# A change to a kernel

A Trainium2 kernel in Tile for eight cores. Each change is traced through the code before it is run; then its result is given, and at the end why.

## The inputs

From the reference program:

~~~python
kernel_name = 'mk_decoder_preln_d1_seqx_r8_6a9439'
~~~

The reference program's inputs, by name, type and shape, before any split over the cores:

~~~text
x: bfloat16 [4, 256, 128]
ctx_1024: bfloat16 [4, 64, 128]
L0_attn_w_qkv: bfloat16 [128, 384]
L0_attn_ln_w: bfloat16 [128]
L0_attn_w_proj: bfloat16 [128, 128]
L0_xattn_ln_gamma: bfloat16 [128]
L0_xattn_ln_beta: bfloat16 [128]
L0_xattn_w_q: bfloat16 [128, 1024]
L0_xattn_w_kv: bfloat16 [128, 2048]
L0_xattn_w_out: bfloat16 [1024, 128]
L0_xattn_b_out: bfloat16 [128]
L0_xattn_gate: bfloat16 [1]
L0_ffn_router_w: bfloat16 [16, 128]
L0_ffn_bias: bfloat16 [16]
L0_ffn_gate_w: bfloat16 [16, 128, 128]
L0_ffn_up_w: bfloat16 [16, 128, 128]
L0_ffn_down_w: bfloat16 [16, 128, 128]
L0_ffn_sh_gate_w: bfloat16 [128, 256]
L0_ffn_sh_up_w: bfloat16 [128, 256]
L0_ffn_sh_down_w: bfloat16 [256, 128]
~~~

## The kernel

This version passes the check below.

~~~python
import ml_dtypes
import numpy as np
import concourse.bass as bass
import concourse.tile as tile
from concourse import mybir
from concourse.libnrt import PhysicalAddress, logical_to_physical_core_id
from concourse.replica_groups import get_dma_mask_from_physical
DP = ("core_a", "core_b", "hbm")
F32 = mybir.dt.float32
F32R = mybir.dt.float32r
F16 = mybir.dt.float16
BF = mybir.dt.bfloat16
I32 = mybir.dt.int32
ALU = mybir.AluOpType
ACT = mybir.ActivationFunctionType
AX = mybir.AxisListType
def input_shard_spec():
    return {
        "x": (("core_a", "core_b"), "hbm", None),
        "ctx_1024": (("core_a", "core_b"), None, None),
    }
def _consts():
    p = np.arange(128)
    pos = p % 16 * 2 + p % 32 // 16
    mask_t = np.where(pos[:, None] > pos[None, :32], -1e30, 0.0)
    mask_s = np.where(pos[None, :32] > pos[:, None], -1e30, 0.0)
    ones_bd = (p[:, None] // 32 == (np.arange(128)[None, :] // 8) % 4).astype(np.float64)
    blk2 = (p[:, None] // 64 == np.arange(2)[None, :]).astype(np.float64)
    c = np.concatenate([mask_t, mask_s, ones_bd, blk2], axis=1)
    return np.ascontiguousarray(c.astype(ml_dtypes.bfloat16))
def kernel(tc: tile.TileContext, ins: dict, outs: list) -> None:
    nc = tc.nc
    sp = nc.sync
    P = 128
    cst = nc.inline_tensor(_consts(), name="kconsts")
    low = nc.inline_tensor(
        np.ascontiguousarray(np.broadcast_to(np.r_[-2.0 - np.arange(16) * 2.0**-19, 3e38], (128, 17)).astype(np.float32)), name="klow"
    )
    with tc.sbuf_pool(name="sb", bufs=1) as sb, tc.psum_pool(name="ps", bufs=1) as ps:
        def st(shape, dt, name):
            return sb.tile(list(shape), dt, name=name)
        def bank(i, shape, dt, name):
            return ps.tile(list(shape), dt, name=name, tag="b%d" % i)
        mine = st([P, 128], BF, "mine")
        near = st([P, 2, 2, 128], BF, "near")
        far = st([P, 2, 2, 128], BF, "far")
        ET = mybir.EngineType
        with tc.manual_schedule(engines={ET.PE, ET.DVE, ET.Activation, ET.Pool, ET.SP}):
            _body(tc, nc, ins, st, bank, cst, low, mine, (near, far))
        with tc.collective(replica_groups=[list(range(8))], shared_outs=[near[:], far[:]], sems=2) as cc:
            for arm in tc.SwitchCoreId([ET.Pool], n=128):
                r = arm.logical % 8
                phys = [logical_to_physical_core_id(arm.logical - r + k, arm.node_id_4) for k in range(8)]
                masks = [get_dma_mask_from_physical(k, phys[0]) for k in phys]
                to = PhysicalAddress.from_phys(phys[0], node_id=arm.node_id_4)
                land, sem = (near, cc.sems[0]) if r < 4 else (far, cc.sems[1])
                pieces = []
                for g in range(4):
                    for i in range(2):
                        o = 32 * g + 16 * i
                        d = 64 * (r % 2) + 16 * g
                        dst = bass.Dst(land[d:d + 16, r // 2 % 2, i, :], rid=to.rid, pnc=to.pnc, write_sem=sem.sem)
                        pieces.append(([bass.Src(mine[o:o + 16, :])], [dst]))
                cc.remote_dma_fused([bass.RemoteDMATransfer(dma_engine_mask=masks[r], pieces=pieces)])
                if r == 0:
                    for h, t in ((0, near), (1, far)):
                        cc.wait_inc(cc.sems[h], sum(bin(m).count("1") for m in masks[4 * h:4 * h + 4]), acquire=[t[:]])
        rows = outs[0][:, :, :].flatten_outer_dims().rearrange("(h s p i) f -> h p s (i f)", h=2, s=2, i=2)
        sp.dma_start(out=rows[0], in_=near[:].rearrange("p s i f -> p s (i f)"))
        sp.dma_start(out=rows[1], in_=far[:].rearrange("p s i f -> p s (i f)"))
def _body(tc, nc, ins, st, bank, cst, low, mine, landing):
    P = 128
    pe, act, dve, pool, sp = nc.tensor, nc.scalar, nc.vector, nc.gpsimd, nc.sync
    x_sb = st([P, 128], BF, "x_sb")
    wqkv = st([P, 384], BF, "wqkv")
    ctx = st([64, 128], BF, "ctx")
    cs_t = st([P, 194], BF, "cs_t")
    lnw = st([P, 128], BF, "lnw")
    wkv = st([P, 2048], BF, "wkv")
    wq2 = st([P, 1024], BF, "wq2")
    wp = st([P, 128], BF, "wp")
    wo2 = st([P, 8, 128], BF, "wo2")
    gb = st([P, 2], BF, "gb")
    gate = st([P, 1], BF, "gate")
    bo = st([P, 1], BF, "bo")
    rw = st([16, 128], BF, "rw")
    rbias = st([P, 16], BF, "rbias")
    masked = st([P, 17], F32, "masked")
    gw = st([P, 18, 128], BF, "gw")
    uw = st([P, 18, 128], BF, "uw")
    dw = st([P, 18, 128], BF, "dw")
    sp.dma_start(out=x_sb[:], in_=ins["x"][:, :, :].flatten_outer_dims())
    act.dma_start(out=wqkv[:], in_=ins["L0_attn_w_qkv"][:, :])
    sp.dma_start(out=ctx[:], in_=ins["ctx_1024"][:, :, :].flatten_outer_dims())
    act.dma_start(out=lnw[:], in_=ins["L0_attn_ln_w"][:].unsqueeze(0).broadcast_to([P, 128]))
    sp.dma_start(out=cs_t[:], in_=cst[:, :])
    sp.dma_start(out=wkv[:], in_=ins["L0_xattn_w_kv"][:, :])
    sp.dma_start(out=wq2[:], in_=ins["L0_xattn_w_q"][:, :])
    sp.dma_start(out=wp[:], in_=ins["L0_attn_w_proj"][:, :])
    sp.dma_start(out=wo2[:], in_=ins["L0_xattn_w_out"][:, :].rearrange("(j p) n -> p j n", p=128))
    sp.dma_start(out=bo[:], in_=ins["L0_xattn_b_out"][:].unsqueeze(1))
    sp.dma_start(out=gw[:, 16:18, :], in_=ins["L0_ffn_sh_gate_w"][:, :].rearrange("d (s f) -> d s f", s=2))
    sp.dma_start(out=uw[:, 16:18, :], in_=ins["L0_ffn_sh_up_w"][:, :].rearrange("d (s f) -> d s f", s=2))
    sp.dma_start(out=gw[:, 0:16, :], in_=ins["L0_ffn_gate_w"][:, :, :].rearrange("e d f -> d e f"))
    sp.dma_start(out=uw[:, 0:16, :], in_=ins["L0_ffn_up_w"][:, :, :].rearrange("e d f -> d e f"))
    sp.dma_start(out=dw[:, 16:18, :], in_=ins["L0_ffn_sh_down_w"][:, :].rearrange("(s f) d -> f s d", s=2))
    sp.dma_start(out=dw[:, 0:16, :], in_=ins["L0_ffn_down_w"][:, :, :].rearrange("e f d -> f e d"))
    ident_t = st([P, 128], BF, "ident")
    id16_t = st([P, 128], F16, "id16")
    onesf = st([P, 128], BF, "onesf")
    kh = st([P, 4, 136], F16, "kh")
    kl = st([P, 4, 136], F16, "kl")
    vh = st([P, 128], F16, "vh")
    sel = st([P, 4, 4, 32], F16, "sel")
    qh = st([P, 4, 160], F16, "qh")
    ql = st([P, 4, 160], F16, "ql")
    dve.memset(onesf[:], 1.0)
    pool.affine_select(
        out=ident_t[:], in_=onesf[:], pattern=[[-1, 128]], compare_op=ALU.is_equal, fill=0.0, base=0, channel_multiplier=1
    )
    pool.tensor_copy(id16_t[:], ident_t[:])
    ident, id16, ones = ident_t[:], id16_t[:], onesf[:]
    c5 = st([P, 4], F32, "c5")
    dve.memset(c5[:, 1:2], 1e-10)
    dve.memset(c5[:, 2:3], -0.5)
    perm = st([P, 128], BF, "perm")
    dve.tensor_copy(
        perm[:].rearrange("p (g i q) -> p g i q", g=4, i=2), ident.rearrange("p (g q i) -> p g i q", g=4, i=2)
    )
    for t in (kh, qh, kl, ql):
        dve.memset(t[:].rearrange("p a x -> p (a x)").bitcast(F32), 0.0)
    dve.tensor_copy(sel[:], id16_t[:].rearrange("p (g k) -> p g k", k=32).unsqueeze(2).broadcast_to([P, 4, 4, 32]))
    pool.dma_start(out=rw[:], in_=ins["L0_ffn_router_w"][:, :])
    pool.dma_start(out=gate[:], in_=ins["L0_xattn_gate"][:].unsqueeze(0).broadcast_to([P, 1]))
    pool.dma_start(out=gb[:, 0:1], in_=ins["L0_xattn_ln_gamma"][:].unsqueeze(1))
    pool.dma_start(out=gb[:, 1:2], in_=ins["L0_xattn_ln_beta"][:].unsqueeze(1))
    w2 = st([P, 128], F32, "w2")
    pool.tensor_tensor(out=w2[:], in0=lnw[:], in1=lnw[:], op=ALU.mult)
    pool.dma_start(out=rbias[:], in_=ins["L0_ffn_bias"][:].unsqueeze(0).broadcast_to([P, 16]))
    mask_t = cs_t[:, 0:32]
    mask_s = cs_t[:, 32:64]
    ones_bd = cs_t[:, 64:192]
    blk2 = cs_t[:, 192:194]
    act.preload_act_table_set("natural_log_exp_and_others")
    def kview(t):
        return t[:, :, 0:128].rearrange("p a (r e) -> p a r e", e=32)[:, :, :, 0:8]
    def qview(t):
        return t[:, :, 0:32]
    def kflat(t, a):
        return t[:].rearrange("p a x -> p (a x)")[:, a * 128:(a + 1) * 128]
    fill_rhs = ones.unsqueeze(1).broadcast_to([P, 2, 128])
    wcount = [0]
    def warm(n, b, m=128):
        t = bank(b, [P, 256], F32, "warm%d" % wcount[0])
        wcount[0] += 1
        for k in range(n):
            pe.matmul(t[0:m, :], ones[:, 0:m], fill_rhs, start=True, stop=True)
    warm(8, 7)
    xT_ps = bank(0, [P, 128], BF, "xT_ps")
    pe.transpose(xT_ps[:], x_sb[:], perm[:])
    xp = bank(3, [P, 128], F32, "xp")
    pe.matmul(xp[:], perm[:], x_sb[:], start=True, stop=True)
    warm(1, 7)
    xT = st([P, 128], BF, "xT")
    dve.tensor_copy(xT[:], xT_ps[:])
    cs_ps, csb, qkv = {}, {}, {}
    for c, o, cb, qb in (("k", 128, 2, 1), ("q", 0, 4, 5), ("v", 256, 6, 0)):
        cs_t2 = bank(cb, [P, 128], F32, "cs_" + c)
        qkv_t = bank(qb, [P, 128], F32, "qkv_" + c)
        cs_ps[c], qkv[c] = cs_t2, qkv_t
        pe.matmul(cs_t2[:], ones, wqkv[:, o:o + 128], start=True, stop=True)
        pe.matmul(qkv_t[:], xT[:], wqkv[:, o:o + 128], start=True, stop=True)
        csb[c] = st([P, 128], F32, "csb_" + c)
        act.copy(csb[c][:], cs_t2[:])
    cT_ps = bank(2, [P, 64], BF, "cT_ps")
    pe.transpose(cT_ps[:], ctx[:], ident[0:64, 0:64])
    cT = st([P, 64], BF, "cT")
    ST = [bank(3, [P, 256], F32, "STa"), bank(7, [P, 256], F32, "STb")]
    for t in ST:
        pe.matmul(t[:], ident, mask_t.unsqueeze(1).broadcast_to([P, 8, 32]), start=True, stop=False)
    warm(4, 4)
    stt = st([P, 6], F32, "stt")
    mv = st([P, 2], F32, "mv")
    nmu = st([P, 1], F32, "nmu")
    epsp = st([P, 1], F32, "epsp")
    kc = st([P, 128], F32, "kc")
    qc = st([P, 128], F32, "qc")
    vc = st([P, 128], F32, "vc")
    ss = st([P, 2], F32, "ss")
    ssq = st([P, 1], F32, "ssq")
    junk = st([P, 2, 128], F32, "junk")
    dve.bn_stats(stt[:], xp[:])
    dve.bn_aggr(mv[:], stt[:])
    dve.tensor_scalar(out=nmu[:], in0=mv[:, 0:1], scalar1=-1.0, scalar2=None, op0=ALU.mult)
    dve.tensor_scalar(out=epsp[:], in0=mv[:, 1:2], scalar1=1e-5, scalar2=1e-6, op0=ALU.add, op1=ALU.mult)
    dve.tensor_scalar(out=ss[:, 1:2], in0=mv[:, 1:2], scalar1=1e-5, scalar2=128.0 * (1.0 - 1e-6), op0=ALU.add, op1=ALU.mult)
    def center(dst, c):
        if c == "v":
            dve.scalar_tensor_tensor(out=dst[:], in0=csb[c][:], scalar=nmu[:], in1=qkv[c][:], op0=ALU.mult, op1=ALU.add)
        else:
            dve.scalar_tensor_tensor(
                out=dst[:], in0=csb[c][:], scalar=mv[:, 0:1], in1=qkv[c][:], op0=ALU.mult, op1=ALU.subtract
            )
    lnk = st([P, 2], F32, "lnk")
    lnq = st([P, 1], F32, "lnq")
    rk = st([P, 2], F32, "rk")
    rq = st([P, 1], F32, "rq")
    center(kc, "k")
    act.activation(out=junk[:, 1, :], in_=kc[:], func=ACT.Square, accum_out=ss[:, 0:1])
    center(qc, "q")
    dve.scalar_tensor_tensor(out=junk[:, 0, :], in0=qc[:], scalar=1.0, in1=qc[:], op0=ALU.mult, op1=ALU.mult, accum_out=ssq[:])
    act.activation(out=lnk[:], in_=ss[:], func=ACT.Ln, bias=epsp[:], scale=1.0 / 128)
    act.activation(out=lnq[:], in_=ssq[:], func=ACT.Ln, bias=epsp[:], scale=1.0 / 128)
    act.activation(out=rk[:], in_=lnk[:], func=ACT.Exp, scale=-0.5)
    act.activation(out=rq[:], in_=lnq[:], func=ACT.Exp, scale=-0.5)
    kw = st([P, 128], F32, "kw")
    center(vc, "v")
    dve.scalar_tensor_tensor(out=kw[:], in0=kc[:], scalar=float(8.0**-0.5), in1=w2[:], op0=ALU.mult, op1=ALU.mult)
    kr = "p (r a d) -> p a r d"
    qr = "p (r e) -> p r e"
    kw_v = kw[:].rearrange(kr, r=4, a=4)
    dve.tensor_scalar(out=kview(kh), in0=kw_v, scalar1=rk[:, 0:1], scalar2=None, op0=ALU.mult)
    act.activation(out=qview(qh), in_=qc[:].rearrange(qr, r=4), func=ACT.Copy, scale=rq[:])
    act.activation(out=vh[:], in_=vc[:], func=ACT.Copy, scale=rk[:, 1:2])
    kn = st([P, 128], F32, "kn")
    qn = st([P, 128], F32, "qn")
    dve.tensor_scalar(out=kn[:], in0=kw[:], scalar1=rk[:, 0:1], scalar2=None, op0=ALU.mult)
    dve.tensor_copy(cT[:], cT_ps[:])
    dve.tensor_tensor(out=kview(kl), in0=kn[:].rearrange(kr, r=4, a=4), in1=kview(kh), op=ALU.subtract)
    pool.tensor_tensor(out=qn[:], in0=qc[:], in1=rq[:].broadcast_to([P, 128]), op=ALU.mult)
    pool.tensor_tensor(out=qview(ql), in0=qn[:].rearrange(qr, r=4), in1=qview(qh), op=ALU.subtract)
    pool.dma_start(out=masked[:], in_=low[:, :])
    def gv(t):
        return t[:].rearrange("p g (a k) -> p a g k", k=32)
    def pv(t, o):
        return t[:, o:o + 4, :].rearrange("p a (g k) -> p a g k", k=32)
    S = [bank(1, [P, 256], F32, "Sa"), None]
    thk_ps = bank(0, [P, 4, 128], F16, "thk_ps")
    tlk_ps = bank(2, [P, 4, 128], F16, "tlk_ps")
    kTh = st([P, 4, 128], F16, "kTh")
    qTh = st([P, 4, 128], F16, "qTh")
    kTl = st([P, 4, 128], F16, "kTl")
    qTl = st([P, 4, 128], F16, "qTl")
    mask_s8 = mask_s.unsqueeze(1).broadcast_to([P, 8, 32])
    pe.matmul(S[0][:], ident, mask_s8, start=True, stop=False)
    thq_ps = bank(4, [P, 4, 128], F16, "thq_ps")
    def transpose4(dst, src):
        for a in range(4):
            pe.transpose(dst[:, a, :], kflat(src, a), id16)
    transpose4(thk_ps, kh)
    transpose4(thq_ps, qh)
    k2_ps = bank(5, [P, 8, 64], F32, "k2_ps")
    def k2_mm(lo, hi):
        for j in range(lo, hi):
            pe.matmul(k2_ps[:, j, :], wkv[:, 128 * j:128 * j + 128], cT[:], start=True, stop=True)
    k2_mm(0, 2)
    transpose4(tlk_ps, kl)
    tlq_ps = bank(6, [P, 4, 128], F16, "tlq_ps")
    transpose4(tlq_ps, ql)
    K2 = 5
    k2 = st([P, 8, 64], F16, "k2")
    v2 = st([P, 8, 64], F16, "v2")
    tg = st([P, 2], F32, "tg")
    bt = st([P, 1], F16, "bt")
    wsum = st([P, 1], F32, "wsum")
    wpc = st([P, 128], F16, "wpc")
    dve.tensor_copy(gv(kTh), pv(thk_ps, 0))
    dve.tensor_copy(gv(qTh), pv(thq_ps, 0))
    act.activation(out=tg[:, 0:1], in_=gate[:], func=ACT.Exp, scale=2.0)
    act.copy(gv(kTl), pv(tlk_ps, 0))
    dve.tensor_copy(gv(qTl), pv(tlq_ps, 0))
    S[1] = bank(0, [P, 256], F32, "Sb")
    pe.matmul(S[1][:], ident, mask_s8, start=True, stop=False)
    k2_mm(2, K2)
    act.activation(out=k2[:, 0:K2, :], in_=k2_ps[:, 0:K2, :], func=ACT.Copy, scale=0.125)
    def gcols(g):
        return slice(128 * (g % 2), 128 * (g % 2) + 128)
    def mm32(out, g, lhsT, rhs, stop):
        for a in range(4):
            o = slice(32 * a, 32 * a + 32)
            pe.matmul(out[o, gcols(g)], lhsT[:, g, o], rhs[:, g, :], start=False, stop=stop)
    for g in range(4):
        mm32(S[g // 2], g, qTh, kTh, g % 2 == 1)
    for kt, qt in ((kTh, qTh), (kTl, qTh), (kTh, qTl)):
        for g in range(4):
            mm32(ST[g // 2], g, kt, qt, False)
    act.activation(out=junk[:, 0, :], in_=wp[:], func=ACT.Copy, scale=-1.0 / 128, accum_out=wsum[:])
    act.activation(out=wpc[:], in_=wp[:], func=ACT.Identity, bias=wsum[:])
    vbh = st([P, 4, 128], F16, "vbh")
    vbh_ps = [bank(4, [P, 2, 128], F32, "vbh_ps0"), bank(2, [P, 2, 128], F32, "vbh_ps1")]
    def vbh_mm(i):
        for g in range(2):
            for a in range(4):
                pe.matmul(vbh_ps[i][32 * a:32 * a + 32, g, :], sel[:, 2 * i + g, a, :], vh[:], start=True, stop=True)
    def vbh_mask(i):
        dve.tensor_tensor(
            out=vbh[:, 2 * i:2 * i + 2, :], in0=vbh_ps[i][:], in1=ones_bd.unsqueeze(1).broadcast_to([P, 2, 128]), op=ALU.mult
        )
    nm = [st([P, 8], BF, "nm%d" % i) for i in range(2)]
    PT = [st([P, 2, 128], F16, "PT%d" % i) for i in range(2)]
    for i in range(2):
        dve.tensor_reduce(nm[i][:], S[i][:].rearrange("p (g k) -> p g k", k=32), axis=AX.X, op=ALU.max, negate=True)
        for g in range(2):
            for a in range(4):
                pe.matmul(
                    ST[i][32 * a:32 * a + 32, gcols(g)],
                    nm[i][:, 4 * g + a:4 * g + a + 1].broadcast_to([P, 32]),
                    ident,
                    start=False,
                    stop=(g == 1),
                )
        act.activation(out=PT[i][:].rearrange("p g c -> p (g c)"), in_=ST[i][:], func=ACT.Exp)
        if i == 0:
            vbh_mm(0)
        else:
            for j in range(K2, 8):
                for a in range(4):
                    o = 128 * j + 32 * a
                    pe.matmul(k2_ps[32 * a:32 * a + 32, j, :], wkv[:, o:o + 32], cT[:], start=True, stop=True)
            act.activation(out=k2[:, K2:8, :], in_=k2_ps[:, K2:8, :], func=ACT.Copy, scale=0.125)
    vbh_mm(1)
    wqT_ps = bank(1, [P, 4, 128], BF, "wqT_ps")
    wqT2_ps = bank(6, [P, 4, 128], BF, "wqT2_ps")
    wqT = st([P, 8, 128], BF, "wqT")
    def wq_t(lo, hi):
        for j in range(lo, hi):
            pe.transpose((wqT_ps, wqT2_ps)[j // 4][:, j % 4, :], wq2[:, 128 * j:128 * j + 128], ident)
    L_ps = [bank(0, [P, 64], F32, "L_ps0"), bank(4, [P, 64], F32, "L_ps1")]
    lnL = st([P, 128], F32, "lnL")
    rL = st([P, 128], F32, "rL")
    def l_mm(i):
        for r in range(4):
            pe.matmul(
                L_ps[i][32 * r:32 * r + 32, :],
                ones_bd[:, 32 * r:32 * r + 32],
                PT[i][:, :, 32 * r:32 * r + 32],
                start=True,
                stop=True,
            )
        act.activation(out=lnL[:, 64 * i:64 * i + 64], in_=L_ps[i][:], func=ACT.Ln)
    wq_t(0, 2)
    l_mm(0)
    l_mm(1)
    wq_t(2, 4)
    for i in range(2):
        act.activation(out=rL[:, 64 * i:64 * i + 64], in_=lnL[:, 64 * i:64 * i + 64], func=ACT.Exp, scale=-1.0)
    dve.tensor_scalar(out=tg[:, 0:1], in0=tg[:, 0:1], scalar1=1.0, scalar2=None, op0=ALU.add)
    dve.reciprocal(tg[:, 1:2], tg[:, 0:1])
    vbh_mask(0)
    dve.tensor_scalar(out=tg[:, 0:1], in0=tg[:, 1:2], scalar1=-2.0, scalar2=1.0, op0=ALU.mult, op1=ALU.add)
    vbh_mask(1)
    dve.tensor_copy(wqT[:, 0:4, :], wqT_ps[:])
    yT = bank(3, [P, 128], F32, "yT")
    for g in range(4):
        for r in range(4):
            o = yT[32 * r:32 * r + 32, 32 * g:32 * g + 32]
            pe.matmul(o, vbh[:, g, 32 * r:32 * r + 32], PT[g // 2][:, g % 2, 32 * r:32 * r + 32], start=True, stop=True)
    x1t = bank(5, [P, 128], F32, "x1")
    x1 = x1t[:]
    pe.matmul(x1, perm[:], x_sb[:], start=True, stop=False, skip_group_check=True)
    wq_t(4, 8)
    v2_ps = bank(7, [P, 8, 64], F32, "v2_ps")
    for j in range(8):
        pe.matmul(v2_ps[:, j, :], wkv[:, 1024 + 128 * j:1024 + 128 * j + 128], cT[:], start=True, stop=True)
    idr = st([P, 128], F32R, "idr")
    pool.tensor_copy(idr[:], ident)
    cm = st([P, 128], BF, "cm")
    pool.tensor_scalar(out=cm[:], in0=ident, scalar1=-1.0 / 128, scalar2=None, op0=ALU.add)
    gbf = st([P, 2], F32, "gbf")
    pool.tensor_copy(gbf[:], gb[:])
    beta = st([P, 1], F16, "beta")
    pool.tensor_copy(beta[:], gb[:, 1:2])
    gs = st([P, 8], F32, "gs")
    pool.memset(gs[:, 4:8], -3e38)
    s63 = st([P, 9], F32, "s6c")
    pool.memset(s63[:, 6:8], 0.0)
    pool.memset(s63[:, 8:9], 128.0 * 1e-5)
    th1 = st([P, 17], F32, "th1")
    pool.memset(th1[:, 16:17], 2e-20)
    for t in landing:
        pool.memset(t[:].rearrange("p s i f -> p (s i f)").bitcast(F32), 0.0)
    yn = st([P, 128], F16, "yn")
    dve.tensor_tensor(out=yn[:], in0=yT[:], in1=rL[:], op=ALU.mult)
    dve.tensor_copy(wqT[:, 4:8, :], wqT2_ps[:])
    G = st([P, 2, 512], F16, "G")
    U = st([P, 2, 4, 128], F16, "U")
    gps = [bank(2, [P, 8, 64], F32, "gp0"), bank(0, [P, 8, 64], F32, "gp1")]
    def g_mm(hf):
        for j in range(4 * hf, 4 * hf + 4):
            for par in range(2):
                pe.matmul(
                    gps[par][:, j, :], wqT[64 * par:64 * par + 64, j, :], k2[64 * par:64 * par + 64, j, :], start=True, stop=True
                )
    x1T_t = bank(3, [P, 144], F32, "x1T")
    x1T = x1T_t[:, 0:128]
    pe.matmul(x1T, cm[:], xT[:], start=True, stop=False, skip_group_check=True)
    pe.matmul(x1T, wpc[:], yn[:], start=False, stop=True, skip_group_check=True)
    pe.matmul(x1, yn[:], wp[:], start=False, stop=True, skip_group_check=True)
    xg = st([P, 128], F32, "xg")
    rwT_ps = bank(1, [P, 16], BF, "rwT_ps")
    pe.transpose(rwT_ps[:], rw[:], ident[0:16, 0:16])
    rwT = st([P, 16], BF, "rwT")
    g_mm(0)
    g_mm(1)
    seen = st([P, 12], F32, "seen")
    touched = [0]
    def touch(src):
        i = touched[0]
        touched[0] += 1
        dve.tensor_copy(seen[:, i:i + 1], src)
    def layer_stats(src, tag):
        s6 = st([P, 6], F32, "s6" + tag)
        m2 = st([P, 2], F32, "m2" + tag)
        dve.bn_stats(s6[:], src)
        dve.bn_aggr(m2[:], s6[:])
        return m2
    pool.tensor_scalar(out=bt[:], in0=bo[:], scalar1=tg[:, 0:1], scalar2=None, op0=ALU.mult)
    sq = st([P, 128], BF, "sq")
    var_ps = bank(4, [P, 128], F32, "var_ps")
    rB2 = st([P, 128], F32, "rB2")
    ln2 = st([P, 128], F32, "ln2")
    act.activation(out=sq[:], in_=x1T, func=ACT.Square)
    act.activation(out=xg[:], in_=x1T, func=ACT.Copy, scale=gbf[:, 0:1])
    act.activation(out=rwT[:], in_=rwT_ps[:], func=ACT.Copy, scale=0.5)
    pe.matmul(var_ps[:], ones, sq[:], start=True, stop=True)
    dve.tensor_copy(v2[:], v2_ps[:])
    ups = [bank(6, [P, 4, 128], F32, "up0"), bank(7, [P, 4, 128], F32, "up1")]
    for par in range(2):
        for j in range(8):
            h2 = j % 2
            pe.matmul(
                ups[par][64 * h2:64 * h2 + 64, j // 2, :],
                v2[64 * par:64 * par + 64, j, :],
                wo2[64 * par:64 * par + 64, j, :],
                start=True,
                stop=True,
            )
    dve.tensor_copy(G[:, 0, :], gps[0][:].rearrange("p j k -> p (j k)"))
    act.activation(out=ln2[:], in_=var_ps[:], func=ACT.Ln, bias=c5[:, 1:2], scale=(1.0 + 1e-5) / 128)
    act.activation(out=rB2[:], in_=ln2[:], func=ACT.Exp, scale=-0.5)
    act.copy(G[:, 1, :], gps[1][:].rearrange("p j k -> p (j k)"))
    xnT = st([P, 128], F16, "xnT")
    dve.tensor_tensor(out=xnT[:], in0=rB2[:], in1=xg[:], op=ALU.mult)
    mv2 = layer_stats(x1, "b")
    xnB = st([P, 128], F16, "xnB")
    act.activation(out=xnB[:], in_=xnT[:], func=ACT.Identity, bias=gbf[:, 1:2])
    act.activation(out=U[:, 0, :, :], in_=ups[0][:], func=ACT.Copy, scale=tg[:, 0:1])
    S2a = [bank(1, [P, 256], F32, "S2a0"), bank(0, [P, 256], F32, "S2a1")]
    bias2 = st([P, 4, 2, 4], F32, "bias2")
    bias2v = bias2[:].rearrange("p g d e -> p g (d e)")
    for d in range(2):
        pool.tensor_scalar(
            out=bias2[:, :, d, :], in0=rbias[:].rearrange("p (g e) -> p g e", e=4), scalar1=2.0, scalar2=1.0, op0=ALU.mult, op1=ALU.add
        )
    ST2 = [None] * 4
    def st2_bank(q, b):
        t = bank(b, [P, 2, 128], F32, "ST2_%d" % q)
        ST2[q] = t[:]
    st2_bank(0, 2)
    def st2_mm(q, rhs, first):
        for k in range(2):
            o = 256 * (q % 2) + 128 * k
            pe.matmul(ST2[q][:, k, :], G[:, q // 2, o:o + 128], rhs, start=first and k == 0, stop=False)
    def st2_mm64(q, rhs, first):
        for k in range(2):
            for h2 in range(2):
                o = 256 * (q % 2) + 128 * k + 64 * h2
                pe.matmul(
                    ST2[q][64 * h2:64 * h2 + 64, k, :], G[:, q // 2, o:o + 64], rhs, start=first and k == 0, stop=False
                )
    beta_b = beta[:].broadcast_to([P, 128])
    def s2a_mm(i, lhsT, first):
        pe.matmul(S2a[i][:], lhsT, G[:, 0, 256 * i:256 * i + 256], start=first, stop=not first)
    s2a_mm(0, beta_b, True)
    pe.matmul(x1T_t[:, 128:144], ones, rwT[:], start=False, stop=True, skip_group_check=True)
    st2_mm(0, beta_b, True)
    pe.matmul(x1T, id16, bt[:].broadcast_to([P, 128]), start=False, stop=False, skip_group_check=True)
    s2a_mm(0, xnT[:], False)
    s2a_mm(1, beta_b, True)
    s2a_mm(1, xnT[:], False)
    st2_mm(0, xnT[:], False)
    S2b = bank(4, [P, 512], F32, "S2b")
    pe.matmul(S2b[:], xnB[:], G[:, 1, :], start=True, stop=True)
    pe.matmul(x1, bt[:].broadcast_to([P, 128]), id16, start=False, stop=False, skip_group_check=True)
    S2 = [S2a[0][:], S2a[1][:], S2b[:, 0:256], S2b[:, 256:512]]
    nrs = st([P, 16], F32, "nrs")
    act.activation(out=nrs[:], in_=x1T_t[:, 128:144], func=ACT.Copy, scale=-1.0)
    nm2 = [st([P, 4], BF, "nm2_%d" % q) for q in range(4)]
    PT2 = [st([P, 2, 128], F16, "PT2_%d" % q)[:] for q in range(4)]
    rl = [st([P, 4], F16, "rl_%d" % q)[:] for q in range(4)]
    PN = [st([P, 2, 128], F16, "PN_%d" % q) for q in range(4)]
    l_ps = [None] * 4
    rlB = [None] * 4
    LB = [2, 6, 4, 1]
    def row_max(q):
        dve.tensor_reduce(nm2[q][:], S2[q].rearrange("p (h k) -> p h k", k=64), axis=AX.X, op=ALU.max, negate=True)
    def sub_max(q):
        for j in range(4):
            h2 = j % 2
            pe.matmul(
                ST2[q][64 * h2:64 * h2 + 64, j // 2, :],
                nm2[q][:, j:j + 1].broadcast_to([P, 64]),
                ident,
                start=False,
                stop=(j >= 2),
            )
    def denominators_mm(q):
        l_ps[q] = bank(LB[q], [P, 4], F32, "l_ps%d" % q)
        for k in range(2):
            for th2 in range(2):
                pe.matmul(
                    l_ps[q][64 * th2:64 * th2 + 64, 2 * k:2 * k + 2],
                    PT2[q][:, k, 64 * th2:64 * th2 + 64],
                    blk2,
                    start=True,
                    stop=True,
                )
    def recip(q):
        with nc.allow_low_precision(reason="fp16 softmax denominators"):
            dve.reciprocal(rl[q], l_ps[q][:])
    def spread(q):
        rlB[q] = bank(LB[q], [P, 2, 128], F16, "rlB%d" % q)
        for j in range(4):
            h2 = j % 2
            pe.transpose(rlB[q][64 * h2:64 * h2 + 64, j // 2, :], rl[q][:, j:j + 1].broadcast_to([P, 64]), id16)
    def norm_p(q):
        dve.tensor_tensor(out=PN[q][:], in0=rlB[q][:], in1=PT2[q], op=ALU.mult)
    def exp_p(q):
        act.activation(out=PT2[q], in_=ST2[q], func=ACT.Exp)
    row_max(0)
    sub_max(0)
    exp_p(0)
    st2_bank(1, 6)
    st2_mm64(1, xnB[:], True)
    row_max(1)
    st2_bank(2, 1)
    st2_mm64(2, xnB[:], True)
    sub_max(1)
    exp_p(1)
    st2_bank(3, 0)
    st2_mm64(3, xnB[:], True)
    row_max(2)
    row_max(3)
    lgm2 = st([P, 16], F16, "lgm2")
    dve.tensor_scalar(out=lgm2[:], in0=nrs[:], scalar1=mv2[:, 0:1], scalar2=-1.0, op0=ALU.mult, op1=ALU.mult)
    sub_max(2)
    exp_p(2)
    denominators_mm(0)
    sub_max(3)
    exp_p(3)
    act.activation(out=U[:, 1, :, :], in_=ups[1][:], func=ACT.Copy, scale=tg[:, 0:1])
    act.preload_act_table_set("silu_and_others")
    denominators_mm(1)
    recip(0)
    recip(1)
    spread(0)
    def u_mm(q, ks=(0, 1)):
        for k in ks:
            for h in range(2):
                pe.matmul(
                    x1t[64 * h:64 * h + 64, :],
                    PN[q][:, k, 64 * h:64 * h + 64],
                    U[:, q // 2, 2 * (q % 2) + k, :],
                    start=False,
                    stop=(q == 3 and k == 1),
                    skip_group_check=True,
                )
    def uT_mm(q, ks=(0, 1)):
        for k in ks:
            for h in range(2):
                pe.matmul(
                    x1T_t[64 * h:64 * h + 64, 0:128],
                    U[:, q // 2, 2 * (q % 2) + k, 64 * h:64 * h + 64],
                    PN[q][:, k, :],
                    start=False,
                    stop=(q == 3 and k == 1),
                    skip_group_check=True,
                )
    denominators_mm(2)
    recip(2)
    norm_p(0)
    denominators_mm(3)
    spread(1)
    recip(3)
    norm_p(1)
    spread(2)
    norm_p(2)
    u_mm(0, (0,))
    spread(3)
    norm_p(3)
    u_mm(0, (1,))
    u_mm(1)
    uT_mm(0)
    u_mm(2)
    uT_mm(1, (0,))
    u_mm(3)
    uT_mm(1, (1,))
    uT_mm(2)
    uT_mm(3)
    mv3 = st([P, 2], F32, "m2c")
    xh = st([P, 128], BF, "xh")
    xl = st([P, 128], BF, "xl")
    dve.bn_stats(s63[:, 0:6], x1)
    act.copy(xh[:], x1T)
    dve.bn_aggr(mv3[:], s63[:])
    rstd3 = st([P, 1], F32R, "rstd3")
    pool.tensor_tensor(out=rstd3[:], in0=mv3[:, 1:2], in1=c5[:, 2:3], op=ALU.pow)
    lgm3 = st([P, 16], F16, "lgm3")
    act.activation(out=lgm3[:], in_=nrs[:], func=ACT.Copy, scale=mv3[:, 0:1])
    dmur = st([P, 1], F16, "dmur")
    dve.tensor_tensor(out=dmur[:], in0=mv2[:, 0:1], in1=mv3[:, 0:1], op=ALU.subtract)
    dve.tensor_tensor(out=xl[:], in0=x1T, in1=xh[:], op=ALU.subtract)
    warm(3, 7)
    lg = bank(4, [P, 16], F32, "lg")
    pe.matmul(lg[:], id16, lgm2[:], start=True, stop=False)
    pe.matmul(lg[:], xh[:], rwT[:], start=False, stop=False)
    pe.matmul(lg[:], id16, lgm3[:], start=False, stop=False)
    pe.matmul(lg[:], xl[:], rwT[:], start=False, stop=True)
    pe.matmul(x1T, dmur[:].broadcast_to([P, 128]), id16, start=False, stop=True, skip_group_check=True)
    xc = st([P, 128], F32, "xc")
    rB3 = bank(0, [P, 128], F32, "rB3")
    pe.matmul(rB3[:], rstd3[:].broadcast_to([P, 128]), idr[:], start=True, stop=True)
    th = st([P, 16], F32, "th")
    act.activation(out=th[:], in_=lg[:], func=ACT.Tanh, scale=rstd3[:].bitcast(F32))
    dve.tensor_copy(xc[:], x1T)
    touch(rB3[:, 0:1])
    warm(3, 7)
    hT = st([P, 128], BF, "hT")
    s2 = st([P, 4, 2, 4], F32, "s2")
    thv = th[:].rearrange("p (g e) -> p g e", e=4)
    pool.tensor_tensor(out=s2[:], in0=thv.unsqueeze(2).broadcast_to([P, 4, 2, 4]), in1=bias2[:], op=ALU.add)
    dve.tensor_tensor(out=hT[:], in0=rB3[:], in1=xc[:], op=ALU.mult)
    grp = [(16, 2), (0, 4), (4, 4), (8, 4), (12, 4)]
    GB = [3, 1, 2, 1, 2]
    UB = [3, 6, 7, 0, 1]
    gp_t, up_t, sg_t, a1_t, us_t, a2_t = [{} for _ in range(6)]
    def gate_mm(i):
        e0, n = grp[i]
        if i == 0:
            both = bank(3, [P, 4, 128], F32, "gups0")
            gp_t[0], up_t[0] = both[:, 0:2, :], both[:, 2:4, :]
        else:
            gp_t[i] = bank(GB[i], [P, n, 128], F32, "gps%d" % i)
        for k in range(n):
            pe.matmul(gp_t[i][:, k, :], gw[:, e0 + k, :], hT[:], start=True, stop=True)
    def up_mm(i):
        e0, n = grp[i]
        if i > 0:
            up_t[i] = bank(UB[i], [P, n, 128], F32, "ups%d" % i)
        for k in range(n):
            pe.matmul(up_t[i][:, k, :], uw[:, e0 + k, :], hT[:], start=True, stop=True)
    def cols(t, lo, hi):
        return t[:].rearrange("p k c -> p (k c)")[:, lo:hi]
    def silu(i):
        sg_t[i] = st([P, grp[i][1], 128], BF, "sg%d" % i)
        act.activation(out=sg_t[i][:], in_=gp_t[i][:], func=ACT.Silu)
    def up_copy(i):
        us_t[i] = st([P, grp[i][1], 128], BF, "us%d" % i)
        act.copy(us_t[i][:], up_t[i][:])
    def a1(i, eng):
        a1_t[i] = st([P, grp[i][1], 128], BF, "a1%d" % i)
        eng.tensor_tensor(out=a1_t[i][:], in0=us_t[i][:] if i in us_t else up_t[i][:], in1=sg_t[i][:], op=ALU.mult)
    s2f = s2[:].rearrange("p g d e -> p g (d e)")
    pr = st([P, 4, 6], F32, "pr")
    dve.tensor_scalar(out=th1[:, 0:16], in0=th[:], scalar1=1.0, scalar2=None, op0=ALU.add)
    dve.tensor_tensor(out=pr[:, :, 0:4], in0=s2f[:, :, 0:4], in1=s2f[:, :, 1:5], op=ALU.add)
    dve.tensor_tensor(out=pr[:, :, 4:6], in0=s2f[:, :, 0:2], in1=s2f[:, :, 2:4], op=ALU.add)
    dve.tensor_reduce(gs[:, 0:4], pr[:], axis=AX.X, op=ALU.max)
    sg_t[1] = st([P, 4, 128], BF, "sg1")
    for h in range(2):
        gph = bank([1, 4][h], [P, 2, 128], F32, "gps1%d" % h)
        for k in range(2):
            pe.matmul(gph[:, k, :], gw[:, 2 * h + k, :], hT[:], start=True, stop=True)
        act.activation(out=sg_t[1][:, 2 * h:2 * h + 2, :], in_=gph[:], func=ACT.Silu)
    up1 = []
    def up1_mm(h):
        t = bank([0, 6][h], [P, 2, 128], F32, "ups1%d" % h)
        up1.append(t)
        for k in range(2):
            pe.matmul(t[:, k, :], uw[:, 2 * h + k, :], hT[:], start=True, stop=True)
    up1_mm(0)
    gate_mm(2)
    silu(2)
    up1_mm(1)
    up_mm(2)
    us_t[2] = st([P, 4, 128], BF, "us2")
    act.copy(cols(us_t[2], 128, 512), cols(up_t[2], 128, 512))
    a1_t[2] = st([P, 4, 128], BF, "a12")
    gate_mm(3)
    silu(3)
    gate_mm(0)
    up_mm(0)
    a1_t[1] = st([P, 4, 128], BF, "a11")
    def a1_piece(lo, hi):
        h = lo // 256
        dve.tensor_tensor(
            out=cols(a1_t[1], lo, hi), in0=cols(up1[h], lo - 256 * h, hi - 256 * h), in1=cols(sg_t[1], lo, hi), op=ALU.mult
        )
    t8 = st([P, 8], F32, "t8")
    dve.max(t8[:], gs[:])
    gm = st([P, 4], I32, "gm")
    dve.tensor_scalar(out=gm[:], in0=gs[:, 0:4], scalar1=t8[:, 1:2], scalar2=None, op0=ALU.is_ge)
    a1_piece(0, 64)
    dve.copy_predicated(
        masked[:, 0:16].rearrange("p (g e) -> p g e", e=4), gm[:].unsqueeze(2).broadcast_to([P, 4, 4]), s2f[:, :, 0:4]
    )
    a1_piece(64, 128)
    e8 = st([P, 8], F32, "e8")
    dve.max(e8[:], masked[:, 0:16])
    a1_piece(128, 192)
    tw = st([P, 17], BF, "tw")
    tws = st([P, 1], F32, "tws")
    dve.scalar_tensor_tensor(out=tw[:], in0=masked[:], scalar=e8[:, 3:4], in1=th1[:], op0=ALU.is_ge, op1=ALU.mult, accum_out=tws[:])
    tws04 = st([P, 1], F32, "tws04")
    pool.tensor_scalar(out=tws04[:], in0=tws[:], scalar1=0.4, scalar2=None, op0=ALU.mult)
    pool.tensor_tensor(out=cols(a1_t[2], 128, 512), in0=cols(us_t[2], 128, 512), in1=cols(sg_t[2], 128, 512), op=ALU.mult)
    cB = [None] * 5
    def spread_cw(g, b):
        cB[g] = bank(b, [P, 4, 128], BF, "cB%d" % g)
        for k in range(4):
            e = 4 * g - 4 + k
            pe.transpose(cB[g][:, k, :], tw[:, e:e + 1].broadcast_to([P, 128]), ident)
    def down(i, src, acc, first, last):
        e0, n = grp[i]
        for k in range(n):
            pe.matmul(acc, src[:, k, :], dw[:, e0 + k, :], start=first and k == 0, stop=last and k == n - 1, skip_group_check=True)
    spread_cw(1, 4)
    up_mm(3)
    a1_piece(192, 256)
    a1_piece(256, 512)
    dve.tensor_tensor(out=cols(a1_t[2], 0, 128), in0=cols(up_t[2], 0, 128), in1=cols(sg_t[2], 0, 128), op=ALU.mult)
    silu(0)
    up_copy(0)
    a1(0, pool)
    gate_mm(4)
    silu(4)
    spread_cw(2, 6)
    up_mm(4)
    up_copy(4)
    xs = st([P, 128], F32R, "xs")
    routed = bank(7, [P, 128], F32, "routed")
    def a2(i, lo=0, hi=4):
        if lo == 0:
            a2_t[i] = st([P, 4, 128], BF, "a2%d" % i)
        dve.tensor_tensor(out=a2_t[i][:, lo:hi, :], in0=cB[i][:, lo:hi, :], in1=a1_t[i][:, lo:hi, :], op=ALU.mult)
    rtw = st([P, 1], F32, "rtw")
    a2(1)
    spread_cw(3, 4)
    a1(3, dve)
    a2(2)
    spread_cw(4, 0)
    down(0, a1_t[0], x1, False, True)
    down(1, a2_t[1], routed[:], True, False)
    act.activation(out=xs[:], in_=x1, func=ACT.Copy, scale=tws04[:])
    down(2, a2_t[2], routed[:], False, False)
    a2(3)
    a1_t[4] = st([P, 4, 128], BF, "a14")
    pool.tensor_tensor(out=a1_t[4][:, 3, :], in0=us_t[4][:, 3, :], in1=sg_t[4][:, 3, :], op=ALU.mult)
    dve.tensor_tensor(out=a1_t[4][:, 0:3, :], in0=us_t[4][:, 0:3, :], in1=sg_t[4][:, 0:3, :], op=ALU.mult)
    touch(cB[4][:, 3, 0:1])
    dve.reciprocal(rtw[:], tws04[:])
    a2(4, 0, 3)
    a2(4, 3, 4)
    for k in range(4):
        if k == 3:
            pe.matmul(routed[:], idr[:], xs[:], start=False, stop=False, skip_group_check=True)
        pe.matmul(routed[:], a2_t[3][:, k, :], dw[:, grp[3][0] + k, :], start=False, stop=False, skip_group_check=True)
    down(4, a2_t[4], routed[:], False, True)
    dve.tensor_tensor(out=mine[:], in0=routed[:], in1=rtw[:].broadcast_to([P, 128]), op=ALU.mult)
~~~

## The check

Each version is built for the chip and then run in the instruction-level simulator with its race detector on. The run must end, and the outputs must be finite and agree with the reference within bounds. A version can fail by a data race, a semaphore race, a deadlock, NaN or inf, wrong values, a read of memory that it has not written, or a refusal by the build. The simulator fills memory that was never written with NaN and refuses most reads of bytes that still belong to an earlier tile. Tile gives a tile its slot at its first write; tiles of one tag take their slots in the order in which the code first writes them, while other ready work may be reordered; a deadlock over slots is found when the kernel is built.

## Change 1, to the kernel above

~~~diff
--- before.py
+++ after.py
@@ -121,7 +121,11 @@
     pool.tensor_copy(id16_t[:], ident_t[:])
     ident, id16, ones = ident_t[:], id16_t[:], onesf[:]
     c5 = st([P, 4], F32, "c5")
-    dve.memset(c5[:, 1:2], 1e-10)
+    eps2 = st([P, 2], BF, "eps2")
+    eps_v = 1e-10 / (1.0 + 1e-5)
+    eps_h = float(np.float32(ml_dtypes.bfloat16(eps_v)))
+    dve.memset(eps2[:, 0:1], eps_h)
+    dve.memset(eps2[:, 1:2], eps_v - eps_h)
     dve.memset(c5[:, 2:3], -0.5)
     perm = st([P, 128], BF, "perm")
     dve.tensor_copy(
@@ -357,8 +361,10 @@
             pe.matmul(o, vbh[:, g, 32 * r:32 * r + 32], PT[g // 2][:, g % 2, 32 * r:32 * r + 32], start=True, stop=True)
     x1t = bank(5, [P, 128], F32, "x1")
     x1 = x1t[:]
-    pe.matmul(x1, perm[:], x_sb[:], start=True, stop=False, skip_group_check=True)
     wq_t(4, 8)
+    var_ps = bank(4, [P, 128], F32, "var_ps")
+    for k in range(2):
+        pe.matmul(var_ps[:], ones, eps2[:, k:k + 1].broadcast_to([P, 128]), start=(k == 0), stop=False)
     v2_ps = bank(7, [P, 8, 64], F32, "v2_ps")
     for j in range(8):
         pe.matmul(v2_ps[:, j, :], wkv[:, 1024 + 128 * j:1024 + 128 * j + 128], cT[:], start=True, stop=True)
@@ -379,26 +385,24 @@
     pool.memset(th1[:, 16:17], 2e-20)
     for t in landing:
         pool.memset(t[:].rearrange("p s i f -> p (s i f)").bitcast(F32), 0.0)
+    x1T_t = bank(2, [P, 144], F32, "x1T")
+    x1T = x1T_t[:, 0:128]
+    pe.matmul(x1T, cm[:], xT[:], start=True, stop=False, skip_group_check=True)
     yn = st([P, 128], F16, "yn")
     dve.tensor_tensor(out=yn[:], in0=yT[:], in1=rL[:], op=ALU.mult)
     dve.tensor_copy(wqT[:, 4:8, :], wqT2_ps[:])
     G = st([P, 2, 512], F16, "G")
     U = st([P, 2, 4, 128], F16, "U")
-    gps = [bank(2, [P, 8, 64], F32, "gp0"), bank(0, [P, 8, 64], F32, "gp1")]
+    gps = [bank(3, [P, 8, 64], F32, "gp0"), bank(0, [P, 8, 64], F32, "gp1")]
     def g_mm(hf):
         for j in range(4 * hf, 4 * hf + 4):
             for par in range(2):
                 pe.matmul(
                     gps[par][:, j, :], wqT[64 * par:64 * par + 64, j, :], k2[64 * par:64 * par + 64, j, :], start=True, stop=True
                 )
-    x1T_t = bank(3, [P, 144], F32, "x1T")
-    x1T = x1T_t[:, 0:128]
-    pe.matmul(x1T, cm[:], xT[:], start=True, stop=False, skip_group_check=True)
     pe.matmul(x1T, wpc[:], yn[:], start=False, stop=True, skip_group_check=True)
-    pe.matmul(x1, yn[:], wp[:], start=False, stop=True, skip_group_check=True)
     xg = st([P, 128], F32, "xg")
     rwT_ps = bank(1, [P, 16], BF, "rwT_ps")
-    pe.transpose(rwT_ps[:], rw[:], ident[0:16, 0:16])
     rwT = st([P, 16], BF, "rwT")
     g_mm(0)
     g_mm(1)
@@ -416,13 +420,14 @@
         return m2
     pool.tensor_scalar(out=bt[:], in0=bo[:], scalar1=tg[:, 0:1], scalar2=None, op0=ALU.mult)
     sq = st([P, 128], BF, "sq")
-    var_ps = bank(4, [P, 128], F32, "var_ps")
     rB2 = st([P, 128], F32, "rB2")
     ln2 = st([P, 128], F32, "ln2")
     act.activation(out=sq[:], in_=x1T, func=ACT.Square)
     act.activation(out=xg[:], in_=x1T, func=ACT.Copy, scale=gbf[:, 0:1])
-    act.activation(out=rwT[:], in_=rwT_ps[:], func=ACT.Copy, scale=0.5)
-    pe.matmul(var_ps[:], ones, sq[:], start=True, stop=True)
+    pe.matmul(var_ps[:], ones, sq[:], start=False, stop=True)
+    pe.matmul(x1, perm[:], x_sb[:], start=True, stop=False, skip_group_check=True)
+    pe.matmul(x1, yn[:], wp[:], start=False, stop=True, skip_group_check=True)
+    pe.transpose(rwT_ps[:], rw[:], ident[0:16, 0:16])
     dve.tensor_copy(v2[:], v2_ps[:])
     ups = [bank(6, [P, 4, 128], F32, "up0"), bank(7, [P, 4, 128], F32, "up1")]
     for par in range(2):
@@ -436,8 +441,9 @@
                 stop=True,
             )
     dve.tensor_copy(G[:, 0, :], gps[0][:].rearrange("p j k -> p (j k)"))
-    act.activation(out=ln2[:], in_=var_ps[:], func=ACT.Ln, bias=c5[:, 1:2], scale=(1.0 + 1e-5) / 128)
+    act.activation(out=ln2[:], in_=var_ps[:], func=ACT.Ln, scale=(1.0 + 1e-5) / 128)
     act.activation(out=rB2[:], in_=ln2[:], func=ACT.Exp, scale=-0.5)
+    act.activation(out=rwT[:], in_=rwT_ps[:], func=ACT.Copy, scale=0.5)
     act.copy(G[:, 1, :], gps[1][:].rearrange("p j k -> p (j k)"))
     xnT = st([P, 128], F16, "xnT")
     dve.tensor_tensor(out=xnT[:], in0=rB2[:], in1=xg[:], op=ALU.mult)
~~~

### Trace

1. The diff, hunk by hunk.
 - Hunk 1: the memset of `c5[:, 1:2]` goes. A BF tile `eps2` [128, 2] gets two DVE memsets, `eps_h` and `eps_v - eps_h`.
 - Hunk 2: the opening matmul of `x1` (tag b5) is removed here. `var_ps` (tag b4) is created earlier, and two matmuls of `ones` with `eps2` open it.
 - Hunk 3: `x1T` [128, 144] F32 moves from tag b3 to b2 and opens before `yn`. `gp0` moves from b2 to b3. The second `x1` matmul and the `rwT_ps` transpose leave this place.
 - Hunk 4: the `sq` matmul becomes `start=False`. Both `x1` matmuls and the `rwT_ps` transpose now follow it, and the `rwT` activation leaves.
 - Hunk 5: the `Ln` loses `bias=c5[:, 1:2]`, and the `rwT` activation follows the `Exp`.

2. `eps2` and the removed constant. Is `c5[:, 1:2]` still read anywhere? Its only reader was the old `Ln`; `pow` reads `c5[:, 2:3]`, whose memset stays. Both columns of `eps2` are written by DVE near the top, ahead of the PE reads. The value: `ones` sums 128 partitions, giving 128·(eps_h + residue) ≈ 128·1e-10/(1+1e-5). The `Ln` scale (1+1e-5)/128 turns that into 1e-10, the old bias. The number is kept, and a BF operand in SBUF is a legal moving operand.

3. The accumulation in `var_ps`. The matmuls are k=0 `start=True`, k=1 `start=False`, then `pe.matmul(var_ps[:], ones, sq[:], start=False, stop=True)`. The Trainium skill's PSUM page says a matmul with `first_mm` clears the bank's written bits and overwrites, and later ones without it add where the bits are set. Does another start fall into that bank meanwhile? Tag b4 runs `cs_q`, the warm tile, `thq_ps`, `vbh_ps0`, `L_ps1`, `var_ps`, `S2b`. `L_ps1` is last read by the `lnL` activation of `l_mm(1)`, printed earlier and independent of `var_ps`. `S2b` is first written after the `Ln` reader in the code. The group is intact.

4. The moved `x1` (tag b5: `qkv_q`, `k2_ps`, `x1`). `pe.matmul(x1, perm[:], x_sb[:], start=True, ...)` is followed directly by the `yn`/`wp` matmul. Is there an earlier reader of `x1`? `layer_stats(x1, "b")` comes after both; the `bt` addition and `u_mm` come later still. `k2_ps` is finished by the second `k2` activation. This closes.

5. The moved `rwT`. Tag b1 runs `wqT_ps`, `rwT_ps`, `S2a0`. The transpose is still issued before `s2a_mm(0, beta_b, True)`, the first write of `S2a0`. The activation that reads `rwT_ps` is on ACT ahead of anything that needs `S2a0`. Its input depends on the transpose alone. `rwT` is then read by `pe.matmul(x1T_t[:, 128:144], ones, rwT[:], ...)`, after its write. No cycle.

6. Tag b3 with its new tenant: `xp`, `STa`, `yT`, `gp0`, then `gups0` in `gate_mm(0)`. `gp0` is first written by `g_mm(0)`, which must wait for `yT`. The reader of `yT` is `dve.tensor_tensor(out=yn[:], in0=yT[:], ...)`, which needs `rL` and the `yT` matmuls, all earlier. The PE instructions ahead of `g_mm(0)` include the `x1T` matmul with `wpc` and `yn`, whose inputs are earlier too. `gp0` is read by the copy to `G[:, 0, :]`, long before `gate_mm(0)`. b3 is sound.

7. Tag b2 with its new tenant. In writing order: `cs_k`, `cT_ps`, `tlk_ps`, `vbh_ps1`, `x1T`, then `ST2_0` by `st2_bank(0, 2)`, then `l_ps0` and `rlB0` because `LB = [2, 6, 4, 1]`, then `gate_mm(2)` and `gate_mm(4)`. The pool is `tc.psum_pool(name="ps", bufs=1)`, so the tag holds one slot. The entry of `x1T` is clear: `vbh_ps1` is read last by `vbh_mask(1)`, printed earlier. Is `x1T` finished when `ST2_0` asks for the slot?

8. First write of `ST2_0`: `st2_mm(0, beta_b, True)`, issued right after the matmul into `x1T_t[:, 128:144]`. The accesses of `x1T` printed after that point are: the `bt` matmul directly behind; `nrs` reading columns 128:144; every `uT_mm(0..3)` writing `x1T_t[64 * h:64 * h + 64, 0:128]`; `act.copy(xh[:], x1T)`; the `xl` subtraction; the `dmur` matmul; and `dve.tensor_copy(xc[:], x1T)`. A tile's slot is released only after all its accessors, so `ST2_0` waits for the `xc` copy.

9. Following that wait backwards. The `xc` copy needs `uT_mm(0)`, which reads `PN[0]`. `norm_p(0)` makes `PN[0]` from `rlB[0]` and `PT2[0]`. `exp_p(0)` makes `PT2[0]` by reading `ST2[0]`. So `ST2_0` waits for the release of `x1T`, and that release waits for a value computed from `ST2_0`. Even the `bt` matmul directly behind `st2_mm(0, beta_b, True)` on PE is an `x1T` access. Reordering other ready work cannot break a cycle of data.

10. Could the old code have had this cycle? There b2 held `gp0`, read by the `G` copy that `st2_mm` itself needs as an operand, so it was always done first; `x1T` sat in b3, whose next tile `gups0` needs `hT` and thus `xc`. No hunk touches `st2_bank(0, 2)` or `LB[0] = 2`. The swap moved two tenants and left b2's later ones where they were.

11. Weighing. The eps constant, the split `var_ps` group and the moves of `x1`, `rwT` and `gp0` hold. The tenancy of b2 does not: a long-lived `x1T` occupies the only slot that `ST2_0` needs in order for `x1T` to finish. This holds on every schedule and stands before any value is computed, so the forecast is a deadlock over slots, found when the kernel is built.

Verdict before the run: it deadlocks (chance of passing: 2 in 100).

### Result

The version deadlocked.

~~~text
concourse.bass_interp.DeadlockException: Deadlock detected!
Tile ST2_0_585 (needed by I-588, InstMatmult from kernel.py::469) is waiting for a slot of tag 'b2' of pool 'ps' (bufs=1); all of that tag's slots are held by x1T_507.
If the tiles on a line above must be live at the same time, raise bufs= for their tag or give some of them another tag.
Core 0, ins I-589, InstMatmult from kernel.py::469 deadlocked waiting for instruction I-588, InstMatmult from kernel.py::469 to start in instruction I-589
Core 0, ins I-590, InstMatmult from kernel.py::483 deadlocked waiting for instruction I-589, InstMatmult from kernel.py::469 to start in instruction I-590
Core 0, ins I-591, InstMatmult from kernel.py::479 deadlocked waiting for instruction I-590, InstMatmult from kernel.py::483 to start in instruction I-591
Core 0, ins I-592, InstMatmult from kernel.py::479 deadlocked waiting for instruction I-591, InstMatmult from kernel.py::479 to start in instruction I-592
Core 0, ins I-593, InstMatmult from kernel.py::479 deadlocked waiting for instruction I-592, InstMatmult from kernel.py::479 to start in instruction I-593
Core 0, ins I-594, InstMatmult from kernel.py::469 deadlocked waiting for instruction I-589, InstMatmult from kernel.py::469 to start in instruction I-594
Core 0, ins I-594, InstMatmult from kernel.py::469 deadlocked waiting for instruction I-593, InstMatmult from kernel.py::479 to start in instruction I-594
Core 0, ins I-595, InstMatmult from kernel.py::469 deadlocked waiting for instruction I-594, InstMatmult from kernels/tile_own_2
~~~

## Trying a fix

Step 9 found it: ST2_0_585, needed by I-588, waits for b2 under bufs=1, held by x1T_507. Tenants l_ps0 and rlB0 would wait likewise through LB[0]. All three need b3, whose gp0 is released after the G copy; x1T keeps b2.

~~~diff
--- before.py
+++ after.py
@@ -463,5 +463,5 @@
         t = bank(b, [P, 2, 128], F32, "ST2_%d" % q)
         ST2[q] = t[:]
-    st2_bank(0, 2)
+    st2_bank(0, 3)
     def st2_mm(q, rhs, first):
         for k in range(2):
@@ -498,5 +498,5 @@
     l_ps = [None] * 4
     rlB = [None] * 4
-    LB = [2, 6, 4, 1]
+    LB = [3, 6, 4, 1]
     def row_max(q):
         dve.tensor_reduce(nm2[q][:], S2[q].rearrange("p (h k) -> p h k", k=64), axis=AX.X, op=ALU.max, negate=True)
~~~

Tag b3 now runs yT, gp0, ST2_0, l_ps0, rlB0, gups0, each finished before the next needs it. Tag b2 passes from x1T to the gate tiles of groups 2 and 4, which need hT and so the xc copy. No tile grows and eight banks remain. The residual risk is a fault in the split var_ps group or the moved x1 and rwT lines that the deadlock hid; none shows in the code. Chance of passing: 91 in 100.

The patched version passed the check.

The run confirms that the patched version builds and passes; it was not run on a chip. The patch cures the fault and keeps every line of the change. "All three need b3" is too strong: they need a tag that `x1T` does not hold and whose earlier tile finishes without them. The moved `x1`, `rwT` and `var_ps` lines were not tested alone.

## Why change 1 failed

The rule that decides the case: with `bufs=1` a tag has one slot, which a tile takes at its first write and keeps until its last access. A tile with a later first write in that tag must not feed any remaining access of the holder, nor may its first write stand ahead of such an access on the same engine where the issue order is fixed. The check's text gives the first-write rule. Before the change, `gp0` protected these lines in `b2`: the copy into `G[:, 0, :]`, its last read, precedes the `st2_mm` that uses `G`.

On a chip. The build stops while the instructions are being ordered, so no program exists and nothing reaches a chip.

The trace in hindsight. The forecast was right. Steps 7 to 9 decided it: step 7 lists the tenants of `b2` in writing order, step 8 finds the later accesses of `x1T`, and step 9 closes the cycle. The message confirms the tag, the holder and the waiting tile. Recounted: seven kinds of later access to `x1T`, all listed. The patched version keeps `eps2`, the split `var_ps` group, the moved `x1` and `rwT` lines and `gp0` in `b3`, so its pass supports the closures of steps 2 to 6, though only together. For step 6 the pass covers a `b3` with three more tenants between `gp0` and `gups0`.

To carry over. When a tile moves to another tag in a pool with `bufs=1`, list each affected tag's tenants in order of first write, and check that no access of a tile depends, by data or by a fixed issue order, on a later tenant, including tenants the change leaves untouched.
